# A change to a kernel

A Trainium2 kernel in Tile for eight cores. Each change is traced through the code before it is run; then its result is given, and at the end why.

## The inputs

From the reference program:

~~~python
kernel_name = 'mk_seq_preln_d1_jaxref_r8_117a78'
~~~

The reference program's inputs, by name, type and shape, before any split over the cores:

~~~text
L0_attn_x: bfloat16 [4, 512, 128]
L0_attn_ln_gamma: bfloat16 [128]
L0_attn_ln_beta: bfloat16 [128]
L0_attn_in_proj_w: bfloat16 [512, 128]
L0_attn_conv_w: bfloat16 [256, 4]
L0_attn_conv_b: bfloat16 [256]
L0_attn_x_proj_w: bfloat16 [40, 256]
L0_attn_dt_proj_w: bfloat16 [256, 8]
L0_attn_dt_proj_b: bfloat16 [256]
L0_attn_A_log: bfloat16 [256, 16]
L0_attn_D: bfloat16 [256]
L0_attn_out_proj_w: bfloat16 [128, 256]
L0_ffn_centroids: bfloat16 [8, 128]
L0_ffn_ln_g: bfloat16 [8, 128]
L0_ffn_ln_b: bfloat16 [8, 128]
L0_ffn_w1: bfloat16 [8, 512, 128]
L0_ffn_b1: bfloat16 [8, 512]
L0_ffn_w2: bfloat16 [8, 128, 512]
L0_ffn_b2: bfloat16 [8, 128]
~~~

## The kernel

This version passes the check below. Lines that stand in the diff are not repeated here, as marked.

~~~python
import concourse.bass as bass
import concourse.tile as tile
from concourse import mybir
AF = mybir.ActivationFunctionType
ALU = mybir.AluOpType
BF = mybir.dt.bfloat16
FH = mybir.dt.float16
F32 = mybir.dt.float32
PSUM = bass.MemoryType.PSUM
ALLC = ("core_a", "core_b", "hbm")
CHUNKS = [256, 256]
L = 512
NE = 4
def input_shard_spec():
    return {
        "L0_attn_x": (("core_b", "hbm"), None, None),
        "L0_attn_dt_proj_w": ("core_a", None),
        "L0_attn_dt_proj_b": ("core_a",),
        "L0_attn_A_log": ("core_a", None),
        "L0_attn_D": ("core_a",),
        "L0_ffn_w1": (ALLC, None, None),
        "L0_ffn_b1": (ALLC, None),
        "L0_ffn_w2": (ALLC, None, None),
        "L0_ffn_ln_g": (ALLC, None),
        "L0_ffn_ln_b": (ALLC, None),
    }
def col(ap):
    return ap.unsqueeze(1)
def kernel(tc, ins, outs):
    nc = tc.nc
    out = outs[0]
    I = {k.replace("L0_attn_", "").replace("L0_ffn_", ""): v for k, v in ins.items()}
    V, S, G, P, Y = nc.vector, nc.scalar, nc.gpsimd, nc.tensor, nc.sync
    offs = [sum(CHUNKS[:i]) for i in range(len(CHUNKS))]
    NCH = len(CHUNKS)
    with tc.tile_pool(name="w", bufs=1) as w, \
# ... lines 37 to 48 stand in the diff
        V.memset(idb[:], 1.0)
        wrm = sb([128, 512], BF, "wrm")
        V.memset(wrm[:], 0.0)
        xt = sb([128, 4, 128], BF, "xt")
        xsrc = I["x"][0].rearrange("(t p) d -> p t d", p=128)
        win = sb([128, 4, 128], BF, "win")
        cw = sb([128, 2, 4], BF, "cw")
        cb = sb([128, 2], BF, "cb")
        gb = sb([128, 2], BF, "gb")
        Al = sb([128, 16], BF, "Al")
        tD = sb([128, 2], BF, "tD")
        dtw = sb([128, 8], BF, "dtw")
        xpH = sb([128, 2, 256], BF, "xpH")
        xpD = sb([8, 256], BF, "xpD")
        w1n = sb([128, 4, 128], BF, "w1n")
        w2n = sb([128, 512], BF, "w2n")
        s3 = sb([128, 6], BF, "s3")
        opn = sb([128, 256], BF, "opn")
        cn = sb([8, 128], BF, "cn")
# ... lines 68 to 79 stand in the diff
        Y.dma_start(xpH[:, 1, :], I["x_proj_w"][24:40, :].unsqueeze(0).to_broadcast([8, 16, 256]))
        Y.dma_start(dtw[:], I["dt_proj_w"][:, :])
        Y.dma_start(xpD[:], I["x_proj_w"][0:8, :])
        Y.dma_start(cb[:], I["conv_b"].rearrange("(h p) -> p h", p=128))
        Y.dma_start(tD[:, 0:1], col(I["dt_proj_b"][:]))
        Y.dma_start(tD[:, 1:2], col(I["D"][:]))
        Y.dma_start(w1n[:], I["w1"][0].rearrange("(t p) d -> p t d", p=128))
        Y.dma_start(w2n[:], I["w2"][0])
        Y.dma_start(s3[:, 0:1], col(I["ln_g"][0]))
        Y.dma_start(s3[:, 1:2], col(I["ln_b"][0]))
        Y.dma_start(s3[:, 2:6], I["b1"][0].rearrange("(t p) -> p t", p=128))
        Y.dma_start(opn[:], I["out_proj_w"][:, :])
        Y.dma_start(cn[:], I["centroids"][:, :])
        Y.dma_start(b2r[:], I["b2"][:, :])
        hv = V.partition_id() // 4
        hp = P.partition_id() // 4
        eps = sb([128, 2], F32, "eps")
        V.memset(eps[:, 0:1], 1e-5)
        V.memset(eps[:, 1:2], 1e-10)
        idh = sb([128, 128], FH, "idh")
        V.tensor_copy(idh[:], idb[:])
        Z = sb([128, 248], FH, "Z")
        V.memset(Z[:], 0.0)
        V.memset(Z[:, 120:128], 1.0)
        G.affine_select(Z[:, 120:128], Z[:, 120:128], pattern=[[-16, 8]], compare_op=ALU.is_ge, fill=0.0, base=0,
                        channel_multiplier=1)
        G.affine_select(Z[:, 120:128], Z[:, 120:128], pattern=[[16, 8]], compare_op=ALU.is_ge, fill=0.0, base=15,
                        channel_multiplier=-1)
        hT = sb([128, L + 3], FH, "hT")
        V.memset(hT[:, 0:3], 0.0)
        yr = [sb([128, 8, c // 8], FH, f"yr{i}") for i, c in enumerate(CHUNKS)]
        fall = [sb([c // 2, 8, 128], BF, f"fall{i}") for i, c in enumerate(CHUNKS)]
        rr = [sb([128, 8, c // 8], FH, f"rr{i}") for i, c in enumerate(CHUNKS)]
        Wall = sb([128, 8, 1028], BF, "Wall")
        with tc.collective(replica_groups=[list(range(8))],
                           shared_outs=[Wall[:]] + [t[:] for t in rr] + [t[:] for t in yr] + [t[:] for t in fall],
                           sems=1 + 3 * NCH) as cc:
            def send(i, dst, src, **kw):
# ... lines 118 to 124 stand in the diff
            dg = sb([128, 2, 4, 128], BF, "dg")
            Wk = sb([128, 2, 4, 128], FH, "Wk")
            for hh in range(2):
                G.tensor_tensor(dg[:, hh], idb[:].unsqueeze(1).to_broadcast([128, 4, 128]),
                                cw[:, hh].unsqueeze(2).to_broadcast([128, 4, 128]), ALU.mult)
            st = sb([128, 4, 6], F32, "st")
            mv = sb([128, 4, 2], F32, "mv")
            for t in range(4):
                V.bn_stats(st[:, t, :], xt[:, t, :])
            for t in range(4):
                V.bn_aggr(mv[:, t, :], st[:, t, :])
# ... lines 136 to 178 stand in the diff
            V.tensor_copy(xpT[:], px4[:])
            cbf = sb([128, 2], F32, "cbf")
# ... lines 181 to 217 stand in the diff
            rid = sb([128, 144], FH, "rid")
            oT = sb([128, 2, 144], FH, "oT")
            V.bn_stats(cst[:, 0:6], cn[:])
            V.bn_aggr(cst[:, 6:8], cst[:, 0:6])
            V.tensor_scalar(cf[:], cn[:], cst[:, 6:7], None, ALU.subtract)
# ... lines 223 to 261 stand in the diff
            def prep_r():
                S.activation(rT[:], pr[:], AF.Copy)
                for c in range(NCH):
                    c0, n = offs[c], CHUNKS[c]
                    send(1 + 2 * NCH + c, rr[c][:], rT[:, c0:c0 + n].rearrange("p (s f) -> p s f", s=8),
                         rearrange="R p S f -> S p R f")
            s3f = sb([128, 6], F32, "s3f")
# ... lines 269 to 302 stand in the diff
                                 rhs=rid[:, 128 + 8 * k:136 + 8 * k], start=(k == 0), stop=(k == 1))
                V.tensor_scalar(oT[:, :, 128:136], pm2[:], 64.0, None, ALU.mult)
# ... lines 305 to 311 stand in the diff
            hs, yz, yps, pas = {}, {}, {}, {}
            seq = []
# ... lines 314 to 344 stand in the diff
                c, g0, per = seq[i]
                n, c0 = CHUNKS[c], offs[c]
                if g0 == 0:
                    hs[c] = kp.tile([128, 16, n], FH, name=f"hs{c}", tag="hs")
# ... lines 349 to 357 stand in the diff
            def ysum():
                i, hC = ylast.pop(0)
# ... lines 360 to 368 stand in the diff
                             stop=(g == 15))
            def gate(c):
                n, c0 = CHUNKS[c], offs[c]
                yz[c] = kp.tile([128, n], FH, name="yz", tag="yz")
                V.tensor_tensor(yz[c][:], yps[c][:], zs[:, c0:c0 + n], ALU.mult)
            def exchange(c):
                send(1 + c, yr[c][:], yz[c][:].rearrange("p (s f) -> p s f", s=8), rearrange="R p S f -> S p R f")
            def post(c):
                n, c0 = CHUNKS[c], offs[c]
                T, F = n // 2, n // 8
                d = {}
                N = min(512, 8 * T)
                last = c == NCH - 1
                def t_(shape, dt, name):
# ... lines 383 to 389 stand in the diff
                    P.matmul(px1[:, 128:136], lhsT=lr, rhs=rid[:, 136:144], start=False, stop=False)
                    for hh in range(2):
                        P.matmul(px1[:], lhsT=lts[hh], rhs=oT[:, hh, 0:136], start=False, stop=False)
                        P.matmul(px1[:, 128:136], lhsT=lts[hh], rhs=oT[:, hh, 136:144], start=False, stop=(hh == 1))
                def s_stats():
                    px1 = d["px1"]
                    s = t_([T, 48], F32, "ss")
                    V.bn_stats(s[:, 0:6], px1[:, 0:128])
                    V.bn_aggr(s[:, 6:8], s[:, 0:6])
                    S.activation(s[:, 16:17], s[:, 7:8], AF.Ln, bias=eps[0:T, 1:2], scale=1.0 + 1e-5)
                    S.activation(s[:, 17:18], s[:, 7:8], AF.Ln, bias=eps[0:T, 0:1])
                    S.activation(s[:, 18:20], s[:, 16:18], AF.Exp, scale=-0.5)
                    V.max(s[:, 8:16], px1[:, 128:136])
                    oh = t_([T, 8], BF, "oh")
                    V.tensor_scalar(oh[:], px1[:, 128:136], s[:, 8:9], None, ALU.is_equal)
                    D = t_([T, 8, T], BF, "D")
                    def mkD(eng, e0, e1):
                        eng.tensor_tensor(D[:, e0:e1], idb[0:T, 0:T].unsqueeze(1).to_broadcast([T, e1 - e0, T]),
                                          oh[:, e0:e1].unsqueeze(2).to_broadcast([T, e1 - e0, T]), ALU.mult)
                    if last:
                        mkD(G, 5, 8)
                        mkD(V, 0, 5)
                        warm(7)
                    else:
                        mkD(G, 0, 8)
                def s_mask():
                    px1, s, oh, D = d["px1"], d["ss"], d["oh"], d["D"]
# ... lines 417 to 448 stand in the diff
                    V.tensor_scalar(gt[:], oh[:], s[:, 23:24], None, ALU.mult)
                    V.tensor_scalar(s[:, 24:25], s[:, 19:20], 1.0, None, ALU.add)
                    V.scalar_tensor_tensor(s[:, 25:26], s[:, 6:7], -1.0, s[:, 19:20], ALU.mult, ALU.mult)
# ... lines 452 to 473 stand in the diff
                def s_out():
                    fin = t_([T, 128], BF, "fin")
                    V.tensor_tensor(fin[:], d["pf"][:], d["base"][:], ALU.add)
                    send(1 + NCH + c, fall[c][:], fin[:], repeat="R p f -> S p R f")
                    for b in range(4):
                        (Y if b < 2 or not last else S).dma_start(out[b, c0:c0 + n, :].rearrange("(r f) d -> f r d", r=8),
                                                      fall[c][b * F:(b + 1) * F])
                return [s_proj, s_stats, s_mask, s_l1, s_l2, s_sel, s_out]
            NS = len(seq)
# ... lines 483 to 504 stand in the diff
                    while ylast:
                        ysum()
                    gate(c)
                    exchange(c)
                    if c == 0:
                        pass
                    pending += post(c)
                    skip = 1
                    continue
                for f in todo.get(i, []):
                    f()
                if c == 1 and i == firstof[1]:
                    prep_b()
                if pending and i > firstof[c]:
                    pending.pop(0)()
            warm(7)
            while pending:
                pending.pop(0)()
~~~

## The check

Each version is built for the chip and then run in the instruction-level simulator with its race detector on. The run must end, and the outputs must be finite and agree with the reference within bounds. A version can fail by a data race, a semaphore race, a deadlock, NaN or inf, wrong values, a read of memory that it has not written, or a refusal by the build. The simulator fills memory that was never written with NaN and refuses most reads of bytes that still belong to an earlier tile. Tile gives a tile its slot at its first write; tiles of one tag take their slots in the order in which the code first writes them, while other ready work may be reordered; a deadlock over slots is found when the kernel is built. The race detector takes semaphore waits and drains, with what follows from them, as order. Queue order serves between TensorE's matmuls and transposes, except in the row-tile case below; on another engine it does not order a compute instruction's write after an earlier compute instruction's read, whatever the distance. It also counts as data races, when nothing orders them, two engines on one PSUM bank and 32-partition quadrant, reads included; two matmuls from different row tiles of one tiling mode into one bank and quadrant; and two Pool instructions in which different Q7 cores both read or both write the same 16 partitions, the cores being counted from each operand's start partition. A wait on an engine's compute instruction covers its earlier compute instructions. Most reads of SBUF or PSUM bytes last written under another tensor's name are refused, padding included.

## Change 1, to the kernel above

~~~diff
--- before.py
+++ after.py
@@ -37,12 +37,8 @@
             tc.tile_pool(name="k", bufs=2) as kp, \
             tc.tile_pool(name="ps", bufs=1, space=PSUM) as pp, \
             tc.manual_schedule():
-        def psA(shape, dt=F32):
-            return pp.tile(shape, dt, name="pa", tag="a", bufs=3)
-        def psM(shape, dt=F32):
-            return pp.tile(shape, dt, name="pm", tag="m", bufs=3)
-        def psB(shape, dt=F32):
-            return pp.tile(shape, dt, name="pb", tag="b", bufs=1)
+        def ps(shape, dt=F32):
+            return pp.tile(shape, dt, name="pm", tag="m", bufs=8)
         def sb(shape, dt, name):
             return w.tile(shape, dt, name=name)
         idb = sb([128, 128], BF, "idb")
@@ -68,12 +64,13 @@
         b2r = sb([8, 128], BF, "b2r")
         Y.dma_start(xt[:, 0:2], xsrc[:, 0:2])
         S.dma_start(xt[:, 2:4], xsrc[:, 2:4])
+        S.preload_act_table_set("natural_log_exp_and_others")
         Y.dma_start(cw[:], I["conv_w"].rearrange("(h p) k -> p h k", p=128))
-        S.dma_start(win[:], I["in_proj_w"].rearrange("(t p) d -> p t d", p=128))
-        S.dma_start(gb[:, 0:1], col(I["ln_gamma"][:]))
-        S.dma_start(gb[:, 1:2], col(I["ln_beta"][:]))
-        S.preload_act_table_set("natural_log_exp_and_others")
-        Y.dma_start(Al[:], I["A_log"][:, :])
+        Y.dma_start(win[:], I["in_proj_w"].rearrange("(t p) d -> p t d", p=128))
+        Y.dma_start(gb[:, 0:1], col(I["ln_gamma"][:]))
+        Y.dma_start(gb[:, 1:2], col(I["ln_beta"][:]))
+        with nc.allow_non_contiguous_dma(reason="small transposed table"):
+            Y.dma_start(Al[:], I["A_log"].rearrange("(g j) s -> (j s) g", j=8))
         G.affine_select(idb[:], idb[:], pattern=[[-1, 128]], compare_op=ALU.is_equal, fill=0.0, base=0,
                         channel_multiplier=1)
         Y.dma_start(xpH[:, 0, :], I["x_proj_w"][8:24, :].unsqueeze(0).to_broadcast([8, 16, 256]))
@@ -118,7 +115,7 @@
                 n = cc.remote_dma_broadcast_einops(dst, src, remote_sem=cc.sems[i], **kw)
                 cc.wait_inc(cc.sems[i], n, acquire=[dst])
             def warm(n):
-                pw = psB([128, 512])
+                pw = ps([128, 512])
                 for _ in range(n):
                     P.matmul(pw[:], lhsT=wrm[:, 0:128], rhs=wrm[:], start=True, stop=True)
             warm(8)
@@ -136,43 +133,40 @@
             lv = sb([128, 2, 4], F32, "lv")
             rs = sb([128, 2, 4], F32, "rs")
             Ae = sb([128, 16], F32, "Ae")
-            S.activation(Ae[:], Al[:], AF.Exp)
             S.activation(lv[:, 0, :], mv[:, :, 1], AF.Ln, bias=eps[:, 1:2], scale=1.0 + 1e-5)
             S.activation(rs[:, 0, :], lv[:, 0, :], AF.Exp, scale=-0.5)
             S.activation(lv[:, 1, :], mv[:, :, 1], AF.Ln, bias=eps[:, 0:1])
             S.activation(rs[:, 1, :], lv[:, 1, :], AF.Exp, scale=-0.5)
+            S.activation(Ae[:], Al[:], AF.Exp)
             S.preload_act_table_set("silu_and_others")
             gbf = sb([128, 2], F32, "gbf")
             V.tensor_copy(gbf[:], gb[:])
-            Ab = sb([128, 16], BF, "Ab")
-            V.tensor_scalar(Ab[:], Ae[:], -1.0, None, ALU.mult)
-            wzn = sb([128, 128], BF, "wzn")
-            V.tensor_copy(wzn[:], win[:, bass.ds(hv + 2, 1), :].rearrange("p a b -> p (a b)"))
             hk = sb([128, 4, 128], FH, "hk")
             for t in range(4):
                 V.tensor_scalar(hk[:, t, :], xt[:, t, :], mv[:, t, 0:1], rs[:, 0, t:t + 1], ALU.subtract, ALU.mult)
+            wzn = sb([128, 128], BF, "wzn")
+            V.tensor_copy(wzn[:], win[:, bass.ds(hv + 2, 1), :].rearrange("p a b -> p (a b)"))
             pk = []
             for hh in range(2):
-                pk.append(psM([128, 512]))
+                pk.append(ps([128, 512]))
                 P.matmul(pk[hh][:], lhsT=win[:, hh, :], rhs=dg[:, hh].rearrange("p a b -> p (a b)"), start=True, stop=True)
-            pz = psM([128, 128], BF)
-            P.transpose(pz[:], wzn[:], idb[:])
-            pT = psA([128, 512], FH)
+            pd = ps([8, 128], BF)
+            P.transpose(pd[:], dtw[:], idb[:])
+            pT = ps([128, 512], FH)
             for t in range(4):
                 P.transpose(pT[:, t * 128:(t + 1) * 128], hk[:, t, :], idh[:])
-            wz = sb([128, 128], BF, "wz")
-            S.activation(Wk[:, 0].rearrange("p a b -> p (a b)"), pk[0][:], AF.Copy)
-            S.activation(wz[:], pz[:], AF.Copy)
-            V.tensor_scalar(hT[:, 3:3 + 256], pT[:, 0:256], gbf[:, 0:1], gbf[:, 1:2], ALU.mult, ALU.add)
-            S.activation(hT[:, 3 + 256:], pT[:, 256:512], AF.Identity, scale=gbf[:, 0:1], bias=gbf[:, 1:2])
-            V.tensor_copy(Wk[:, 1].rearrange("p a b -> p (a b)"), pk[1][:])
-            pd = psM([8, 128], BF)
-            P.transpose(pd[:], dtw[:], idb[:])
-            dtwT = sb([8, 128], BF, "dtwT")
-            px4 = psM([128, 4, 128], BF)
+            pz = ps([128, 128], BF)
+            P.transpose(pz[:], wzn[:], idb[:])
+            px4 = ps([128, 4, 128], BF)
             for k in range(2):
                 for hh in range(2):
                     P.transpose(px4[:, k * 2 + hh, :], xpH[:, k, hh * 128:hh * 128 + 128], idb[:])
+            wz = sb([128, 128], BF, "wz")
+            S.activation(Wk[:, 0].rearrange("p a b -> p (a b)"), pk[0][:], AF.Copy)
+            V.tensor_scalar(hT[:, 3:], pT[:], gbf[:, 0:1], gbf[:, 1:2], ALU.mult, ALU.add)
+            V.tensor_copy(wz[:], pz[:])
+            V.tensor_copy(Wk[:, 1].rearrange("p a b -> p (a b)"), pk[1][:])
+            dtwT = sb([8, 128], BF, "dtwT")
             xpT = sb([128, 4, 128], BF, "xpT")
             Wdt = sb([128, 2, 128], FH, "Wdt")
             V.tensor_copy(dtwT[:], pd[:])
@@ -181,37 +175,33 @@
             V.tensor_copy(cbf[:], cb[:])
             xc = sb([128, 2, L], FH, "xc")
             zs = sb([128, L], FH, "zs")
-            pzz = psA([128, L])
-            P.matmul(pzz[:], lhsT=wz[:], rhs=hT[:, 3:], start=True, stop=True)
-            S.activation(zs[:], pzz[:], AF.Silu)
             for hh in range(2):
-                px = psA([128, L])
+                px = ps([128, L])
                 for k in range(4):
                     P.matmul(px[:], lhsT=Wk[:, hh, k, :], rhs=hT[:, k:k + L], start=(k == 0), stop=(k == 3))
                 S.activation(xc[:, hh, :], px[:], AF.Silu, bias=cbf[:, hh:hh + 1])
                 if hh == 0:
-                    pw = psM([128, 2, 128])
+                    pzz = ps([128, L])
+                    P.matmul(pzz[:], lhsT=wz[:], rhs=hT[:, 3:], start=True, stop=True)
+                    S.activation(zs[:], pzz[:], AF.Silu)
+                    pw = ps([128, 2, 128])
                     for k in range(2):
                         P.matmul(pw[:, k, :], lhsT=xpD[:, k * 128:k * 128 + 128], rhs=dtwT[:], start=True, stop=True)
                     V.tensor_copy(Wdt[:], pw[:])
             S.preload_act_table_set("softplus")
-            selA = sb([128, 16, 8, 16], BF, "selA")
             selE = sb([128, NE, 8, 16], FH, "selE")
-            if NE:
-                G.tensor_copy(selE[:].rearrange("p g j s -> p (g j) s"),
-                              idb[:, 0:8 * NE].unsqueeze(2).to_broadcast([128, 8 * NE, 16]))
-            for q in range(4):
-                G.tensor_tensor(selA[:, 4 * q:4 * q + 4].rearrange("p g j s -> p (g j) s"),
-                                idb[:, 32 * q:32 * q + 32].unsqueeze(2).to_broadcast([128, 32, 16]),
-                                Ab[:].unsqueeze(1).to_broadcast([128, 32, 16]), ALU.mult)
+            G.tensor_copy(selE[:].rearrange("p g j s -> p (g j) s"),
+                          idb[:, 0:8 * NE].unsqueeze(2).to_broadcast([128, 8 * NE, 16]))
+            Asc = sb([128, 16], F32, "Asc")
+            G.tensor_scalar(Asc[:], Ae[:], -1.0, None, ALU.mult)
             tDf = sb([128, 2], F32, "tDf")
             V.tensor_copy(tDf[:], tD[:])
             dD = sb([128, 128], FH, "dD")
             V.tensor_scalar(dD[:], idh[:], tDf[:, 1:2], 1.0 / 64, ALU.mult, ALU.mult)
             rk = sb([128, 4, 128], FH, "rk")
             for t in range(4):
-                V.tensor_scalar(rk[:, t, :], xt[:, t, :], mv[:, t, 0:1], rs[:, 1, t:t + 1], ALU.subtract, ALU.mult)
-            V.tensor_tensor(rk[:], rk[:], xt[:], ALU.add)
+                G.tensor_scalar(rk[:, t, :], xt[:, t, :], mv[:, t, 0:1], rs[:, 1, t:t + 1], ALU.subtract, ALU.mult)
+            G.tensor_tensor(rk[:], rk[:], xt[:], ALU.add)
             cf = sb([8, 128], F32, "cf")
             cst = sb([8, 8], F32, "cst")
             ch = sb([8, 2, 128], FH, "ch")
@@ -223,39 +213,39 @@
             V.tensor_copy(ch[:, 0, :], cf[:])
             V.tensor_tensor(ch[:, 1, :], cf[:], ch[:, 0, :], ALU.subtract)
             V.tensor_copy(rid[:, 0:128], idh[:])
-            pdt = psM([128, L])
-            pBC = psB([128, 2, L])
-            pB, pC = pBC[:, 0, :], pBC[:, 1, :]
+            pB = ps([128, L])
+            pC = ps([128, L])
+            pdt = ps([128, L])
             for hh in range(2):
                 P.matmul(pdt[:], lhsT=Wdt[:, hh, :], rhs=xc[:, hh, :], start=(hh == 0), stop=(hh == 1))
             for k, pbc in ((0, pB), (1, pC)):
                 for hh in range(2):
-                    P.matmul(pbc, lhsT=xpT[:, 2 * k + hh, :], rhs=xc[:, hh, :], start=(hh == 0), stop=(hh == 1))
+                    P.matmul(pbc[:], lhsT=xpT[:, 2 * k + hh, :], rhs=xc[:, hh, :], start=(hh == 0), stop=(hh == 1))
             Bs = sb([128, L], FH, "Bs")
             Cs = sb([128, L], FH, "Cs")
-            sp = sb([128, L], F32, "sp")
-            dth = sb([128, 2, L], BF, "dth")
-            du = sb([128, L], FH, "du")
+            pk_ = [sb([128, 3 * n], FH, f"pk{c}") for c, n in enumerate(CHUNKS)]
+            dts = [pk_[c][:, 0:2 * n].bitcast(F32) for c, n in enumerate(CHUNKS)]
+            dus = [pk_[c][:, 2 * n:3 * n] for c, n in enumerate(CHUNKS)]
+            dth = sb([128, 2, CHUNKS[0]], BF, "dth")
+            dub = [sb([128, 16, 3 * n], FH, f"dub{c}") for c, n in enumerate(CHUNKS)]
+            n0 = CHUNKS[0]
             for c in range(NCH):
+                S.activation(dts[c], pdt[:, offs[c]:offs[c] + CHUNKS[c]], AF.Softplus, bias=tDf[:, 0:1])
+            S.preload_act_table_set("natural_log_exp_and_others")
+            def make_du(c):
                 sl = slice(offs[c], offs[c] + CHUNKS[c])
-                S.activation(sp[:, sl], pdt[:, sl], AF.Softplus, bias=tDf[:, 0:1])
-            S.preload_act_table_set("natural_log_exp_and_others")
-            def after_dt(c):
-                sl = slice(offs[c], offs[c] + CHUNKS[c])
-                V.scalar_tensor_tensor(du[:, sl], sp[:, sl], 0.125,
+                V.scalar_tensor_tensor(dus[c], dts[c], 0.125,
                                        xc[:, bass.ds(hv, 1), sl].rearrange("p a b -> p (a b)"), ALU.mult, ALU.mult)
-                V.tensor_copy(dth[:, 0, sl], sp[:, sl])
-                V.tensor_tensor(dth[:, 1, sl], sp[:, sl], dth[:, 0, sl], ALU.subtract)
-                V.tensor_scalar(Bs[:, sl], pBC[:, 0, sl], 0.125, None, ALU.mult)
-            after_dt(0)
-            dub = sb([128, 16, L], FH, "dub")
             def spread(c):
-                c0, n = offs[c], CHUNKS[c]
+                n = CHUNKS[c]
                 for g in range(NE if c == 0 else 0, 16):
-                    (S if c == 0 and g in (NE + 1, NE + 3) else Y).dma_start(dub[:, g, c0:c0 + n],
-                                du[8 * g:8 * g + 8, c0:c0 + n].unsqueeze(1).to_broadcast([8, 16, n]))
+                    Y.dma_start(dub[c][:, g, :], pk_[c][8 * g:8 * g + 8, :].unsqueeze(1).to_broadcast([8, 16, 3 * n]))
+            V.tensor_scalar(Bs[:], pB[:], 0.125, None, ALU.mult)
+            make_du(0)
             spread(0)
-            pr = psM([128, 512], FH)
+            V.tensor_copy(dth[:, 0, :], dts[0])
+            V.tensor_tensor(dth[:, 1, :], dts[0], dth[:, 0, :], ALU.subtract)
+            pr = ps([128, 512], FH)
             for t in range(4):
                 P.transpose(pr[:, t * 128:(t + 1) * 128], rk[:, t, :], idh[:])
             rT = sb([128, 512], FH, "rT")
@@ -269,34 +259,34 @@
             pay = sb([128, 1028], BF, "pay")
             w1T = sb([128, 512], BF, "w1T")
             def prep_w1():
-                p1 = psM([128, 512], BF)
+                p1 = ps([128, 512], BF)
                 for t in range(4):
                     P.transpose(p1[:, t * 128:(t + 1) * 128], w1n[:, t, :], idb[:])
                 G.tensor_copy(s3f[:], s3[:])
                 S.activation(w1T[:], p1[:], AF.Copy)
                 S.activation(pay[:, 0:512], p1[:], AF.Copy, scale=s3f[:, 0:1])
             def prep_w2():
-                p2 = psM([128, 512], BF)
+                p2 = ps([128, 512], BF)
                 for t in range(4):
                     P.transpose(p2[:, t * 128:(t + 1) * 128], w2n[:, t * 128:(t + 1) * 128], idb[:])
                 S.activation(pay[:, 512:1024], p2[:], AF.Copy)
-                p3 = psM([128, 4])
+                p3 = ps([128, 4])
                 for t in range(4):
                     P.matmul(p3[:, t:t + 1], lhsT=w1T[:, t * 128:(t + 1) * 128], rhs=s3[:, 1:2], start=True, stop=True)
                 V.tensor_tensor(pay[:, 1024:1028], p3[:], s3f[:, 2:6], ALU.add)
             def send_w():
                 send(0, Wall[:], pay[:], repeat="R p f -> S p R f")
             def prep_o():
-                pcc = psM([128, 2, 8], FH)
+                pcc = ps([128, 2, 8], FH)
                 for k in range(2):
                     P.transpose(pcc[:, k, :], ch[:, k, :], idh[0:8, 0:8])
                 S.activation(rid[:, 128:144], pcc[:].rearrange("p a b -> p (a b)"), AF.Copy)
-                po = psM([128, 2, 128], BF)
+                po = ps([128, 2, 128], BF)
                 for hh in range(2):
                     P.transpose(po[:, hh, :], opn[:, hh * 128:(hh + 1) * 128], idb[:])
                 S.activation(oT[:, :, 0:128], po[:], AF.Copy, scale=64.0)
             def prep_m():
-                pm2 = psM([128, 2, 8])
+                pm2 = ps([128, 2, 8])
                 for hh in range(2):
                     for k in range(2):
                         P.matmul(pm2[:, hh, :], lhsT=opn[:, hh * 128:(hh + 1) * 128],
@@ -305,7 +295,7 @@
                 V.scalar_tensor_tensor(oT[:, :, 136:144], pm2[:], 64.0, oT[:, :, 128:136], ALU.mult, ALU.subtract)
             bT = sb([8, 4, 128], BF, "bT")
             def prep_b():
-                pb = psM([8, 4, 128], BF)
+                pb = ps([8, 4, 128], BF)
                 for t in range(4):
                     P.transpose(pb[:, t, :], Wall[:, :, 1024 + t], idb[:])
                 S.activation(bT[:], pb[:], AF.Copy)
@@ -314,31 +304,34 @@
             for c in range(NCH):
                 per = 512 // CHUNKS[c]
                 seq += [(c, g0, per) for g0 in range(0, 16, per)]
+            bts = {}
             def decay(i):
                 c, g0, per = seq[i]
                 n, c0 = CHUNKS[c], offs[c]
-                pa = psA([128, per * n])
+                a = kp.tile([128, per, n], F32, name="aa", tag="aa", bufs=5)
+                if c == 0 and g0 < NE:
+                    pe = ps([128, per, n])
+                    for j in range(per):
+                        for k in range(2):
+                            P.matmul(pe[:, j, :], lhsT=selE[:, g0 + j].rearrange("p j s -> p (j s)"),
+                                     rhs=dth[:, k, :], start=(k == 0), stop=(k == 1))
                 for j in range(per):
-                    for k in range(2):
-                        P.matmul(pa[:, j * n:(j + 1) * n], lhsT=selA[:, g0 + j].rearrange("p j s -> p (j s)"),
-                                 rhs=dth[:, k, c0:c0 + n], start=(k == 0), stop=(k == 1))
-                S.activation(pa[:], pa[:], AF.Exp)
-                pas[i] = pa
-            bts = {}
+                    src = pe[:, j, :] if c == 0 and g0 < NE else dub[c][:, g0 + j, 0:2 * n].bitcast(F32)
+                    S.activation(a[:, j, :], src, AF.Exp, scale=Asc[:, g0 + j:g0 + j + 1])
+                pas[i] = a
             def inputs_b(i):
                 c, g0, per = seq[i]
                 n, c0 = CHUNKS[c], offs[c]
-                b = kp.tile([128, per, n], F32, name="bb", tag="bb", bufs=4)
+                b = kp.tile([128, per, n], F32, name="bb", tag="bb", bufs=5)
+                Bb = Bs[:, c0:c0 + n].unsqueeze(1).to_broadcast([128, per, n])
                 if c == 0 and g0 < NE:
-                    pe = psM([128, per * n])
+                    pe = ps([128, per, n])
                     for j in range(per):
-                        P.matmul(pe[:, j * n:(j + 1) * n], lhsT=selE[:, g0 + j].rearrange("p j s -> p (j s)"),
-                                 rhs=du[:, c0:c0 + n], start=True, stop=True)
-                    V.tensor_tensor(b[:], pe[:].rearrange("p (a b) -> p a b", a=per),
-                                    Bs[:, c0:c0 + n].unsqueeze(1).to_broadcast([128, per, n]), ALU.mult)
+                        P.matmul(pe[:, j, :], lhsT=selE[:, g0 + j].rearrange("p j s -> p (j s)"),
+                                 rhs=dus[0], start=True, stop=True)
+                    V.tensor_tensor(b[:], pe[:], Bb, ALU.mult)
                 else:
-                    G.tensor_tensor(b[:], dub[:, g0:g0 + per, c0:c0 + n],
-                                    Bs[:, c0:c0 + n].unsqueeze(1).to_broadcast([128, per, n]), ALU.mult)
+                    G.tensor_tensor(b[:], dub[c][:, g0:g0 + per, 2 * n:3 * n], Bb, ALU.mult)
                 bts[i] = b
             ylast = []
             def scans(i):
@@ -349,9 +342,9 @@
                 for j in range(per):
                     g = g0 + j
                     init = 0.0 if c == 0 else hs[c - 1][:, g, CHUNKS[c - 1] - 1:CHUNKS[c - 1]]
-                    V.tensor_tensor_scan(hs[c][:, g, :], pas[i][:, j * n:(j + 1) * n], bts[i][:, j, :], init,
+                    V.tensor_tensor_scan(hs[c][:, g, :], pas[i][:, j, :], bts[i][:, j, :], init,
                                          ALU.mult, ALU.add)
-                hC = kp.tile([128, per, n], FH, name="hC", tag="hC", bufs=3)
+                hC = kp.tile([128, per, n], FH, name="hC", tag="hC", bufs=6)
                 V.tensor_tensor(hC[:], hs[c][:, g0:g0 + per, :],
                                 Cs[:, c0:c0 + n].unsqueeze(1).to_broadcast([128, per, n]), ALU.mult)
                 ylast.append((i, hC))
@@ -360,9 +353,11 @@
                 c, g0, per = seq[i]
                 n, c0 = CHUNKS[c], offs[c]
                 if g0 == 0:
-                    yps[c] = psM([128, n])
+                    yps[c] = ps([128, n])
                     P.matmul(yps[c][:], lhsT=dD[:], rhs=xc[:, bass.ds(hp, 1), c0:c0 + n], start=True, stop=False)
-                P.matmul(yps[c][:], lhsT=wrm[:, 0:128], rhs=wrm[:, 0:n], start=False, stop=False)
+                if c == NCH - 1 and g0 >= 10:
+                    for _ in range(2):
+                        P.matmul(yps[c][:], lhsT=wrm[:, 0:128], rhs=wrm[:, 0:n], start=False, stop=False)
                 for j in range(per):
                     g = g0 + j
                     P.matmul(yps[c][:], lhsT=Z[:, 120 - 8 * g:248 - 8 * g], rhs=hC[:, j, :], start=False,
@@ -383,7 +378,7 @@
                     d[name] = kp.tile(shape, dt, name=name, tag=name)
                     return d[name]
                 def s_proj():
-                    px1 = d["px1"] = psM([T, 136])
+                    px1 = d["px1"] = ps([T, 136])
                     lts = [yr[c][:, 4 * hh:4 * hh + 4, :].rearrange("p b f -> p (b f)") for hh in range(2)]
                     lr = rr[c][:, 0:4, :].rearrange("p b f -> p (b f)")
                     P.matmul(px1[:], lhsT=lr, rhs=rid[:, 0:136], start=True, stop=False)
@@ -417,32 +412,33 @@
                     xh = t_([T, 128], BF, "xh")
                     V.tensor_scalar(xh[:], px1[:, 0:128], s[:, 6:7], s[:, 18:19], ALU.subtract, ALU.mult)
                     V.tensor_scalar(s[:, 20:21], s[:, 8:9], s[:, 19:20], -80.0, ALU.mult, ALU.max)
-                    po_ = psM([8, T], BF)
+                    po_ = ps([8, T], BF)
                     P.transpose(po_[:], oh[:], idb[0:T, 0:T])
                     ohT = t_([8, T], BF, "ohT")
                     V.tensor_copy(ohT[:], po_[:])
-                    pxm = psB([128, 8 * T])
-                    for k in range(8 * T // N):
-                        P.matmul(pxm[:, k * N:(k + 1) * N], lhsT=xh[:],
-                                 rhs=D[:].rearrange("p e t -> p (e t)")[:, k * N:(k + 1) * N], start=True, stop=True)
                     S.activation(s[:, 21:22], s[:, 20:21], AF.Exp, scale=-1.0)
                     xm = t_([128, 8 * T], BF, "xm")
                     for k in range(8 * T // N):
+                        pxm = ps([128, N])
+                        P.matmul(pxm[:], lhsT=xh[:],
+                                 rhs=D[:].rearrange("p e t -> p (e t)")[:, k * N:(k + 1) * N], start=True, stop=True)
                         if last and k:
-                            V.tensor_copy(xm[:, k * N:(k + 1) * N], pxm[:, k * N:(k + 1) * N])
+                            V.tensor_copy(xm[:, k * N:(k + 1) * N], pxm[:])
                         else:
-                            S.activation(xm[:, k * N:(k + 1) * N], pxm[:, k * N:(k + 1) * N], AF.Copy)
+                            S.activation(xm[:, k * N:(k + 1) * N], pxm[:], AF.Copy)
                 def s_l1():
                     s, oh, xm, ohT, px1 = d["ss"], d["oh"], d["xm"], d["ohT"], d["px1"]
-                    ph = psM([128, 4, T])
+                    phs = [ps([128, 2, T]) for _ in range(2)]
                     hr = t_([128, 4, T], BF, "hr")
                     for t in range(4):
-                        P.matmul(ph[:, t, :], lhsT=bT[:, t, :], rhs=ohT[:], start=True, stop=False)
-                        for e in range(8):
-                            P.matmul(ph[:, t, :], lhsT=Wall[:, e, t * 128:(t + 1) * 128],
-                                     rhs=xm[:, e * T:(e + 1) * T], start=False, stop=(e == 7))
-                        if t % 2:
-                            S.activation(hr[:, t - 1:t + 1], ph[:, t - 1:t + 1], AF.Relu)
+                        P.matmul(phs[t // 2][:, t % 2, :], lhsT=bT[:, t, :], rhs=ohT[:], start=True, stop=False)
+                    for k in range(2):
+                        for t in range(4):
+                            for e in range(4 * k, 4 * k + 4):
+                                P.matmul(phs[t // 2][:, t % 2, :], lhsT=Wall[:, e, t * 128:(t + 1) * 128],
+                                         rhs=xm[:, e * T:(e + 1) * T], start=False, stop=(e == 7))
+                            if k and t % 2:
+                                S.activation(hr[:, t - 1:t + 1], phs[t // 2][:], AF.Relu)
                     V.tensor_scalar(s[:, 22:23], s[:, 21:22], 1.0, None, ALU.add)
                     V.reciprocal(s[:, 23:24], s[:, 22:23])
                     gt = t_([T, 8], BF, "gt")
@@ -452,22 +448,24 @@
                     base = t_([T, 128], F32, "base")
                     S.activation(base[:], px1[:, 0:128], AF.Identity, scale=s[:, 24:25], bias=s[:, 25:26])
                 def s_l2():
-                    pg = psM([8, T], BF)
+                    pg = ps([8, T], BF)
                     P.transpose(pg[:], d["gt"][:], idb[0:T, 0:T])
                     gtT = t_([8, T], BF, "gtT")
                     V.tensor_copy(gtT[:], pg[:])
-                    po2 = d["po2"] = psB([T, 8, 128])
+                    d["po2"] = []
                     for k in range(2):
+                        po2 = ps([T, 4, 128])
+                        d["po2"].append(po2)
                         for t in range(4):
-                            P.matmul(po2[:, 4 * k:4 * k + 4, :], lhsT=d["hr"][:, t, :],
+                            P.matmul(po2[:], lhsT=d["hr"][:, t, :],
                                      rhs=Wall[:, 4 * k:4 * k + 4, 512 + t * 128:640 + t * 128], start=(t == 0),
                                      stop=(t == 3))
                 def s_sel():
                     sel = t_([T, 8, 128], BF, "sel")
-                    pf = d["pf"] = psM([T, 128])
+                    pf = d["pf"] = ps([T, 128])
                     P.matmul(pf[:], lhsT=d["gtT"][:], rhs=b2r[:], start=True, stop=False)
                     for k in range(2):
-                        V.tensor_tensor(sel[:, 4 * k:4 * k + 4], d["po2"][:, 4 * k:4 * k + 4],
+                        V.tensor_tensor(sel[:, 4 * k:4 * k + 4], d["po2"][k][:],
                                         d["gt"][:, 4 * k:4 * k + 4].unsqueeze(2).to_broadcast([T, 4, 128]), ALU.mult)
                         for e in range(4 * k, 4 * k + 4):
                             P.matmul(pf[:], lhsT=idb[0:T, 0:T], rhs=sel[:, e, :], start=False, stop=(e == 7))
@@ -483,22 +481,20 @@
             todo = {1: [prep_r], 2: [prep_w1], 3: [prep_w2], 4: [send_w, prep_o], 5: [prep_m]}
             pending = []
             firstof = {c: min(i for i, q in enumerate(seq) if q[0] == c) for c in range(NCH)}
-            for i in range(2):
-                decay(i)
-            for i in range(2):
-                inputs_b(i)
-            sl0 = slice(0, CHUNKS[0])
-            V.tensor_copy(Cs[:, sl0], pBC[:, 1, sl0])
-            after_dt(1)
-            spread(1)
-            V.tensor_copy(Cs[:, CHUNKS[0]:], pBC[:, 1, CHUNKS[0]:])
+            inputs_b(0)
+            decay(0)
+            V.tensor_copy(Cs[:], pC[:])
+            inputs_b(1)
+            decay(1)
             for i in range(NS):
                 c, g0, per = seq[i]
                 if i + 2 < NS:
+                    inputs_b(i + 2)
                     decay(i + 2)
-                    if not (i + 2 < NE // seq[0][2]):
-                        inputs_b(i + 2)
                 scans(i)
+                if i == 1:
+                    make_du(1)
+                    spread(1)
                 if i and seq[i][0] == seq[i - 1][0] and len(ylast) > 1:
                     ysum()
                 if i + 1 == NS or seq[i + 1][0] != c:
~~~

### Trace

1. Hunks in order.
- Pools: tags a(3), m(3), b(1) become one PSUM tag m with 8 slots.
- Loads: `win` and `gb` go to the sync queue; `Al` becomes a transposed load.
- `warm`: uses `ps`.
- Prep: `Ab` goes, `Ae` moves after the Ln/Exp pairs, `wz` and the whole of `hT` go to VectorE.
- Conv: `pzz` follows the first `px`; `selA` is replaced by `Asc`; `rk` goes to Pool.
- Projection: `pB`, `pC`, `pdt` take one bank each; `pk_` packs fp32 dt and fp16 du; `dub` is per chunk, [128,16,768].
- Prep functions: renamed allocations only.
- `decay`/`inputs_b`: SBUF tile `aa` (5 slots), `bb` 5, `hC` 6.
- `ysum`: filler matmuls only late in the last chunk.
- `s_mask`: `pxm` per half. `s_l1`: `phs`, two tiles of [128,2,T], new loop order. `s_l2`/`s_sel`: `po2` as a list.
- Driver: `inputs_b` before `decay`; `make_du(1)` and `spread(1)` at i == 1.

2. PSUM space. The largest tiles, `ps([128, 512])`, `ps([T, 4, 128])` with T = 128, and `pe` [128,2,256], are 2048 B of fp32. Eight slots of 2 KiB are 16 KiB, the whole PSUM partition; the space fits exactly.

3. Can slots of tag m deadlock? At prep, `pk` x2, `pd`, `pT`, `pz` and `px4` are six live tiles, seven with the warm tile, which is released after its own matmuls. Later `pB`, `pC`, `pdt`, `pr` are four; the Softplus activations release `pdt`, the `Bs` write releases `pB`, and a `pe` or two joins `pC` and `pr`. `yps[0]` then lives beside at most two prep tiles. In chunk 1, `yps[1]` and `px1` live with `po_` and two `pxm`, later with two `phs`: at most five. `yps[1]` does outlive ten allocations, which would matter if slots were reused strictly in turn. The earlier code held `yps[0]` across six tag-m allocations with three slots, so a free slot need not be the oldest. No cycle appears.

4. Slots in SBUF. `decay(i + 2)` precedes `scans(i)`: `aa` holds tiles i, i+1, i+2, three of five. `bb` is the same. `hC` waits in `ylast` for at most about two entries, against six. SBUF growth: `dub` goes from 16 KiB to 2 x 24 KiB, `selA` (4 KiB) leaves, `aa` adds 10 KiB, `bb` 2 KiB, `hC` 3 KiB. The visible large buffers stay well below 208 KiB.

5. Does `Al` hold the right rows? `"(g j) s -> (j s) g"` has offset 128g + 16j + s; j and s merge at step 1, so partition p = 16j + s, column g. `Asc[:, g]` is then -exp(A_log[8g+j, s]). `dub[c][:, g, :]` comes from rows `8 * g:8 * g + 8` broadcast 16 times, so partition 16j + s holds dt of row 8g + j. The factors match, and so does the `selE` route for g below 4.

6. Operand legality. `selE` is fp16 against bf16 `dth`; `wz` (bf16) against `hT` (fp16) is already multiplied. `Asc` is an fp32 [128,1] scale on ScalarE. Pool reads only SBUF in the `rk` and `Asc` lines. `src` starts at 1536g bytes, a multiple of four.

7. First writes. `make_du(0)` writes `dus[0]` after Softplus wrote `dts[0]`; `spread(0)` reads all 768 columns, both parts written. `Bs` is written before `inputs_b(0)`, `Cs` before `scans(0)`. `spread(1)` is emitted at i = 1; chunk 1 first reads `dub[1]` at i = 6 through `inputs_b(8)`. `pk_` keeps its own name under the bitcast. All these reads follow their writers.

8. Does the packed DMA hurt? It moves fp32 bits as fp16 elements; a low half can look like an fp16 NaN. The consumer reads it back with `.bitcast(F32)`, so a bit copy is exact. Whether the simulator inspects the moved elements for finiteness is not in the printed lines; it stays a residual risk.

9. Written bits, `pe` in `decay`. j = 0 runs k = 0 (start) and k = 1 before j = 1 starts. The second start clears bits over the bank, but the first group is complete and its data stay. Correct. `pw`, `p3` and `pm2` also finish each group before the next.

10. Written bits in `s_l1`. The new loop first issues `P.matmul(phs[t // 2][:, t % 2, :], lhsT=bT[:, t, :], rhs=ohT[:], start=True, stop=False)` for t = 0, 1, 2, 3. Tile `phs[0]` is one bank: t = 0 covers fp32 columns 0..127, t = 1 columns 128..255, both over 128 partitions. The Trainium skill's PSUM page says a first_mm matmul clears the bits of the whole 2 KiB bank over the quadrants it writes, not only its own columns. After t = 0, bits 0..127 are set. After t = 1, bits 0..127 are clear and 128..255 set. Data of t = 0 remain.

11. Next, k = 0, t = 0, e = 0 writes columns 0..127 with `start=False`. The bits are clear, so it overwrites the bias product, then sets the bits; e = 1..3 add, and k = 1 adds e = 4..7. The result is the sum over experts without the `bT` term. For t = 1 the bits are set and the bias survives. `phs[1]` repeats this: t = 2 loses its bias, t = 3 keeps it. The old code ran all eight experts of t before the next start, so no group was open across a start.

12. Does the loss reach the output? `bT` comes from `Wall[:, :, 1024 + t]`, that is `p3` (w1 times `ln_b`) plus `b1`. Half of the 512 hidden units go through Relu without it, then into `po2`, `sel`, `pf`, `fin`, for both chunks. The values are finite. If `ln_b` and `b1` were all zero the loss would vanish; the drawing of inputs is not printed.

13. Remaining places. `s_mask` evacuates each `pxm` from its own bank. The Relu of `phs[0]` reads a different bank from the following writes to `phs[1]`. `po2[k]` groups sit in separate banks. In `s_sel`, `pf` has one start, the rest accumulate.

14. Weighing. No slot cycle, unwritten read or unordered pair was found. The one fault traced through printed lines is two accumulation groups open in one bank, each begun with a start, which drops the first-layer bias for hidden blocks 0 and 2 on every schedule. By the PSUM page it raises no error on a chip, so the likely forecast is finite but wrong values, and a finiteness check on the packed DMA would be the alternative failure.

Verdict before the run: it gives wrong values (chance of passing: 24 in 100).

### Result

The version produced NaN or inf.

~~~text
concourse.bass_interp.WorkerFailure: Worker process crashed during simulation: 1 (exit code 1), 2 (exit code 1), 3 (exit code 1), 4 (exit code 1), 5 (exit code 1), 6 (exit code 1), 7 (exit code 1), 8 (exit code 1)
Worker 1 raised bass_rust.NonfiniteError: pk0_304 has 1104 nan elements, 1.123046875%
(The other workers' errors are in this exception's `raised`, and on stderr.)
~~~

## Trying a fix

Step 8 named this risk: `spread(0)` reads `pk0` as 8 x 16 x 768 = 98304 fp16 elements, 1104 of them NaN-patterned fp32 low halves. Packing as fp32 cures it, since finite fp16 pairs never form fp32 NaN. Steps 10 and 11's lost bias is mended too, one bank per block.

~~~diff
--- before.py
+++ after.py
@@ -224,9 +224,9 @@
             Bs = sb([128, L], FH, "Bs")
             Cs = sb([128, L], FH, "Cs")
-            pk_ = [sb([128, 3 * n], FH, f"pk{c}") for c, n in enumerate(CHUNKS)]
-            dts = [pk_[c][:, 0:2 * n].bitcast(F32) for c, n in enumerate(CHUNKS)]
-            dus = [pk_[c][:, 2 * n:3 * n] for c, n in enumerate(CHUNKS)]
+            pk_ = [sb([128, 3 * n // 2], F32, f"pk{c}") for c, n in enumerate(CHUNKS)]
+            dts = [pk_[c][:, 0:n] for c, n in enumerate(CHUNKS)]
+            dus = [pk_[c][:, n:3 * n // 2].bitcast(FH) for c, n in enumerate(CHUNKS)]
             dth = sb([128, 2, CHUNKS[0]], BF, "dth")
-            dub = [sb([128, 16, 3 * n], FH, f"dub{c}") for c, n in enumerate(CHUNKS)]
+            dub = [sb([128, 16, 3 * n // 2], F32, f"dub{c}") for c, n in enumerate(CHUNKS)]
             n0 = CHUNKS[0]
             for c in range(NCH):
@@ -240,5 +240,5 @@
                 n = CHUNKS[c]
                 for g in range(NE if c == 0 else 0, 16):
-                    Y.dma_start(dub[c][:, g, :], pk_[c][8 * g:8 * g + 8, :].unsqueeze(1).to_broadcast([8, 16, 3 * n]))
+                    Y.dma_start(dub[c][:, g, :], pk_[c][8 * g:8 * g + 8, :].unsqueeze(1).to_broadcast([8, 16, 3 * n // 2]))
             V.tensor_scalar(Bs[:], pB[:], 0.125, None, ALU.mult)
             make_du(0)
@@ -317,5 +317,5 @@
                                      rhs=dth[:, k, :], start=(k == 0), stop=(k == 1))
                 for j in range(per):
-                    src = pe[:, j, :] if c == 0 and g0 < NE else dub[c][:, g0 + j, 0:2 * n].bitcast(F32)
+                    src = pe[:, j, :] if c == 0 and g0 < NE else dub[c][:, g0 + j, 0:n]
                     S.activation(a[:, j, :], src, AF.Exp, scale=Asc[:, g0 + j:g0 + j + 1])
                 pas[i] = a
@@ -332,5 +332,5 @@
                     V.tensor_tensor(b[:], pe[:], Bb, ALU.mult)
                 else:
-                    G.tensor_tensor(b[:], dub[c][:, g0:g0 + per, 2 * n:3 * n], Bb, ALU.mult)
+                    G.tensor_tensor(b[:], dub[c][:].bitcast(FH)[:, g0:g0 + per, 2 * n:3 * n], Bb, ALU.mult)
                 bts[i] = b
             ylast = []
@@ -429,15 +429,15 @@
                 def s_l1():
                     s, oh, xm, ohT, px1 = d["ss"], d["oh"], d["xm"], d["ohT"], d["px1"]
-                    phs = [ps([128, 2, T]) for _ in range(2)]
+                    phs = [ps([128, T]) for _ in range(4)]
                     hr = t_([128, 4, T], BF, "hr")
                     for t in range(4):
-                        P.matmul(phs[t // 2][:, t % 2, :], lhsT=bT[:, t, :], rhs=ohT[:], start=True, stop=False)
+                        P.matmul(phs[t][:], lhsT=bT[:, t, :], rhs=ohT[:], start=True, stop=False)
                     for k in range(2):
                         for t in range(4):
                             for e in range(4 * k, 4 * k + 4):
-                                P.matmul(phs[t // 2][:, t % 2, :], lhsT=Wall[:, e, t * 128:(t + 1) * 128],
+                                P.matmul(phs[t][:], lhsT=Wall[:, e, t * 128:(t + 1) * 128],
                                          rhs=xm[:, e * T:(e + 1) * T], start=False, stop=(e == 7))
-                            if k and t % 2:
-                                S.activation(hr[:, t - 1:t + 1], phs[t // 2][:], AF.Relu)
+                            if k:
+                                S.activation(hr[:, t, :], phs[t][:], AF.Relu)
                     V.tensor_scalar(s[:, 22:23], s[:, 21:22], 1.0, None, ALU.add)
                     V.reciprocal(s[:, 23:24], s[:, 22:23])
~~~

The DMA now moves finite fp32 values, and byte counts are unchanged at 24 KiB per `dub`. Each hidden block owns a bank, so no start clears another group's bits. In `s_l1`, `yps[1]`, `px1` and four `phs` make six of eight slots. The new risks are the bitcast of the three-dimensional `dub` view and some slot wait or race that the early stop hid; both look small. Chance of passing: 77 in 100.

The patched version passed the check.

The run confirms that the packing in fp32 and the four-bank `s_l1` pass together; it was not run on a chip. Neither hunk ran alone. The packing moves the same bytes, so it only suits the check, while separate banks cure the lost bias. Given up are the paired Relu and two more PSUM slots. That `spread(0)` made the reported read is an inference: `pk0` itself also has 128 x 768 = 98304 fp16 elements.

## Why change 1 failed

The printed check fails NaN, and the moved bits were judged as fp16. Of 65536 fp16 patterns 2046 are NaN, so 32768 roughly random low halves give about 1023. Before the change dt lay in `sp`, declared F32, and only du, declared FH, was moved by `spread`, so each was read in its own dtype.

On a chip only the checker objects: the DMA copies without a cast, which the Trainium skill's DMA page calls memcpy, and the consumer reads the bits back as F32.

The trace in hindsight. Step 8 found the place and left it as "a residual risk", saying that inspection of moved elements "is not in the printed lines". The check as printed fails NaN or inf, and `pk_` was visibly FH over fp32 bits. Counting the low halves at about 3% would have made a NaN near certain, and ahead of `s_l1`. Step 14 therefore ranked a later fault first.

Steps 10 and 11 hold by the skill's PSUM page. Neither run tested that fault alone. It would harm a chip wherever the bias is nonzero, but it did not cause this result. The patched version does not have it: each of the four `phs` tiles has a bank and one start of its own.

To carry over. When a change moves bits of one dtype through a view of another, alone or packed with others, read every moved bit pattern in the dtype of the view through which it is read and estimate how many come out NaN; fp32 bits read through an fp16 view give about 3% in the low halves where those are roughly random.
